# A change to a kernel

A Trainium2 kernel in Tile for eight cores. Each change is traced through the code before it is run; then its result is given, and at the end why.

## The inputs

From the reference program:

~~~python
kernel_name = 'mk_flamingo_gated_d1_seqx_r8_caec54'
~~~

The reference program's inputs, by name, type and shape, before any split over the cores:

~~~text
x: bfloat16 [4, 256, 256]
ctx_1024: bfloat16 [4, 256, 128]
fside_BxSx2_0: bfloat16 [4, 256, 2]
g_xattn: bfloat16 [1]
g_ffn: bfloat16 [1]
L0_xattn_Wq: bfloat16 [256, 256]
L0_xattn_Wkv: bfloat16 [128, 512]
L0_xattn_Wout: bfloat16 [256, 256]
L0_xattn_bout: bfloat16 [256]
L0_ffn_router_weight: bfloat16 [64, 256]
L0_ffn_gate_up_proj: bfloat16 [64, 256, 192]
L0_ffn_down_proj: bfloat16 [64, 96, 256]
~~~

## The kernel

This version passes the check below.

~~~python
import numpy as np
from contextlib import ExitStack
import concourse.bass as bass
import concourse.tile as tile
from concourse import mybir
BF16 = mybir.dt.bfloat16
F16 = mybir.dt.float16
F32 = mybir.dt.float32
ALU = mybir.AluOpType
ACTF = mybir.ActivationFunctionType
PSUM = bass.MemoryType.PSUM
N_CORES = 8
CS = (slice(0, 192), slice(192, 256))
GROUPS = [list(range(N_CORES))]
E, I, D = 64, 96, 256
CAP = 128.0
SHIFT = -5.0
TWO_PI = float(2 * np.pi) * (1 - 2e-7)
MAGIC = 12582912.0
def input_shard_spec():
    return {
        "x": (("core_a", "core_b"), "hbm", None),
        "ctx_1024": (("core_a", "core_b"), None, None),
        "fside_BxSx2_0": (("core_a", "core_b"), None, None),
    }
def _consts():
    upper = np.triu(np.ones((128, 128), np.float16), 1)
    hmask = ((np.arange(128)[:, None] // 8) % 4 == np.arange(4)[None, :]).astype(np.float16)
    p, c = np.arange(128)[:, None], np.arange(8)[None, :]
    after = ((p > c) & (p < 8)).astype(np.float16)
    own = (p == c).astype(np.float16)
    return np.concatenate([upper, np.repeat(hmask, 128, axis=1), after, own], axis=1)
def kernel(tc: tile.TileContext, ins: dict, outs: list) -> None:
    nc = tc.nc
    out = outs[0]
    x, ctx, pos = ins["x"], ins["ctx_1024"], ins["fside_BxSx2_0"]
    wq, wkv = ins["L0_xattn_Wq"], ins["L0_xattn_Wkv"]
    wout, bout = ins["L0_xattn_Wout"], ins["L0_xattn_bout"]
    rw, gu, dn = ins["L0_ffn_router_weight"], ins["L0_ffn_gate_up_proj"], ins["L0_ffn_down_proj"]
    V, A, G = nc.vector, nc.scalar, nc.gpsimd
    with ExitStack() as st:
        st.enter_context(tc.manual_schedule(engines={mybir.EngineType.Activation, mybir.EngineType.DVE, mybir.EngineType.PE}))
        cp = st.enter_context(tc.tile_pool(name="const", bufs=1))
        wk = st.enter_context(tc.tile_pool(name="work", bufs=1))
        pt = st.enter_context(tc.tile_pool(name="ps_t", bufs=2, space=PSUM))
        po = st.enter_context(tc.tile_pool(name="ps_o", bufs=1, space=PSUM))
        pos_sb = cp.tile([128, 2, 2], BF16, name="pos_sb")
        nc.sync.dma_start(out=pos_sb[:], in_=pos[0, :, :].rearrange("(k p) c -> p k c", p=128))
        x_sb = cp.tile([128, D], BF16, name="x_sb")
        nc.sync.dma_start(out=x_sb[:], in_=x[0, :, :])
        ctx_sb = cp.tile([128, 2, 128], BF16, name="ctx_sb")
        nc.sync.dma_start(out=ctx_sb[:], in_=ctx[0, :, :].rearrange("(k p) c -> p k c", p=128))
        wkv_sb = cp.tile([128, 512], BF16, name="wkv_sb")
        nc.sync.dma_start(out=wkv_sb[:], in_=wkv[:, :])
        wq_sb = cp.tile([128, 2, D], BF16, name="wq_sb")
        nc.sync.dma_start(out=wq_sb[:], in_=wq[:, :].rearrange("(p j) c -> p j c", j=2))
        cst = cp.tile([128, 656], F16, name="cst")
        cdram = nc.inline_tensor(_consts(), name="kconst")
        nc.sync.dma_start(out=cst[:], in_=cdram[:, :])
        gts = cp.tile([128, 2], BF16, name="gts")
        nc.sync.dma_start(out=gts[:, 0:1], in_=ins["g_xattn"][:].unsqueeze(0).to_broadcast([128, 1]))
        nc.sync.dma_start(out=gts[:, 1:2], in_=ins["g_ffn"][:].unsqueeze(0).to_broadcast([128, 1]))
        wo_sb = cp.tile([128, 2, D], BF16, name="wo_sb")
        rw_sb = cp.tile([64, D], BF16, name="rw_sb")
        bo_sb = cp.tile([1, D], BF16, name="bo_sb")
        nc.sync.dma_start(out=wo_sb[:], in_=wout[:, :].rearrange("(j p) c -> p j c", p=128))
        nc.sync.dma_start(out=rw_sb[:], in_=rw[:, :])
        nc.sync.dma_start(out=bo_sb[:], in_=bout[:].unsqueeze(0))
        gu_sb, dn_sb = [], []
        for c in range(16):
            es = slice(4 * c, 4 * c + 4)
            g_ = cp.tile([128, 4, 2, 192], BF16, name=f"gu{c}")
            nc.sync.dma_start(out=g_[:], in_=gu[es, :, :].rearrange("e (p j) f -> p e j f", j=2))
            gu_sb.append(g_)
        dnv = dn[:, :, :].rearrange("e i h -> (e i) h").rearrange("(b p) h -> p b h", p=128)
        held = []
        for c in range(24):
            d_ = cp.tile([128, 2, D], BF16, name=f"dn{c}")
            ld = nc.sync.dma_start(out=d_[:], in_=dnv[:, 2 * c:2 * c + 2, :])
            dn_sb.append(d_)
            held.append(ld)
        upper = cst[:, 0:128]
        hm_full = cst[:, 128:640].rearrange("p (h q) -> p h q", h=4)
        A.preload_act_table_set("silu_and_others")
        zt = cp.tile([128, 256], BF16, name="zt")
        V.memset(zt[:], 0.0)
        QB = cp.tile([128, 2, 16, 128], F16, name="QB")
        V.memset(QB[:, 0], 0.0)
        V.memset(QB[:, 1, 0:11], 0.0)
        pid_v = nc.snap(nc.vector.partition_id())
        idb = cp.tile([128, 128], BF16, name="idb")
        G.memset(idb[:], 1.0)
        G.affine_select(out=idb[:], in_=idb[:], pattern=[[-1, 128]], compare_op=ALU.is_equal, fill=0.0, base=0, channel_multiplier=1)
        idh = cp.tile([128, 128], F16, name="idh")
        G.tensor_copy(idh[:], idb[:])
        ident = idh[:]
        oneb = cp.tile([1, 128], BF16, name="oneb")
        G.memset(oneb[:], 1.0)
        tiny = cp.tile([1, 16, 9], BF16, name="tiny")
        G.memset(tiny[:], 0.0)
        G.memset(tiny[:, :, 8:9], 1e-20)
        vaug = cp.tile([128, 2, 32, 9], F16, name="vaug")
        G.memset(vaug[:], 1.0)
        ones = cp.tile([128, 128], F16, name="ones")
        G.memset(ones[:], 1.0)
        G.memset(QB[:, 1, 11:16], 0.0)
        ps = ExitStack()
        pbig = ps.enter_context(tc.tile_pool(name="ps_s", bufs=2, space=PSUM))
        wz = pbig.tile([128, 224], F32, name="wz", tag="s")
        def warm(n, wz=wz):
            for _ in range(n):
                nc.tensor.matmul(wz[:], lhsT=zt[:, 0:128], rhs=zt[:, 0:224], start=True, stop=True)
        warm(16)
        ang = wk.tile([128, 2, 2, 2, 2, 2], F32, name="ang")
        pb = pos_sb[:].unsqueeze(3).to_broadcast([128, 2, 2, 2])
        for h_, fr in ((0, 1.0), (1, 0.01)):
            V.tensor_scalar(ang[:, :, 0, :, h_], pb, fr / (2 * np.pi), 0.0, ALU.mult, ALU.add)
            V.tensor_scalar(ang[:, :, 1, :, h_], pb, fr / (2 * np.pi), 0.25, ALU.mult, ALU.add)
        angf = ang[:].rearrange("a b c d e f -> a (b c d e f)")
        kk = wk.tile([128, 32], F32, name="kk")
        V.tensor_scalar(kk[:], angf, MAGIC, MAGIC, ALU.add, ALU.subtract)
        V.tensor_tensor(kk[:], angf, kk[:], ALU.subtract)
        sc = wk.tile([128, 2, 2, 8], F16, name="sc")
        A.activation(sc[:].rearrange("a b c d -> a (b c d)"), kk[:], ACTF.Sin, scale=TWO_PI)
        A.preload_act_table_set("natural_log_exp_and_others")
        def rstd(mv, nm):
            rs = wk.tile([128, 1], F32, name=f"rs_{nm}")
            lv = wk.tile([128, 1], F32, name=f"lv_{nm}")
            A.activation(lv[:], mv[:, 1:2], ACTF.Ln, bias=1e-5)
            A.activation(rs[:], lv[:], ACTF.Exp, scale=-0.5)
            return rs
        wkr = cp.tile([128, D], BF16, name="wkr")
        wk5 = wkv_sb[:, 0:D].rearrange("p (c r) -> p c r", r=2)
        wkr5 = wkr[:].rearrange("p (c r) -> p c r", r=2)
        G.tensor_scalar(wkr5[:, :, 0], wk5[:, :, 1], -1.0, 0.0, ALU.mult, ALU.add)
        G.tensor_copy(wkr5[:, :, 1], wk5[:, :, 0])
        wqr = cp.tile([128, 2, D], BF16, name="wqr")
        wq5 = wq_sb[:].rearrange("p j (c r) -> p (j c) r", r=2)
        wqr5 = wqr[:].rearrange("p j (c r) -> p (j c) r", r=2)
        G.tensor_scalar(wqr5[:, :, 0], wq5[:, :, 1], -1.0, 0.0, ALU.mult, ALU.add)
        G.tensor_copy(wqr5[:, :, 1], wq5[:, :, 0])
        st1 = wk.tile([128, 6], F32, name="st1")
        V.bn_stats(st1[:], x_sb[:])
        scx = wk.tile([128, 3, 2, 16, 8], F16, name="scx")
        V.tensor_copy(
            scx[:, 0:2].rearrange("p t s h d -> p (t s) h d"),
            sc[:].rearrange("p t s d -> p (t s) d").unsqueeze(2).to_broadcast([128, 4, 16, 8]))
        mv1 = wk.tile([128, 2], F32, name="mv1")
        V.bn_aggr(mv1[:], st1[:])
        xc = wk.tile([128, D], F16, name="xc")
        V.tensor_scalar(xc[:], x_sb[:], mv1[:, 0:1], None, ALU.subtract)
        rs1 = rstd(mv1, "1")
        pu = ps.enter_context(tc.tile_pool(name="ps_u", bufs=1, space=PSUM))
        cT_ps = pt.tile([128, 2, 128], BF16, name="cT_ps", tag="t")
        for k in range(2):
            nc.tensor.transpose(cT_ps[:, k, :], ctx_sb[:, k, :], idb[:])
        rp = cp.tile([128, 3, 2, 128], F16, name="rp")
        rpk_ps = pu.tile([128, 2, 2, 128], F16, name="rpk_ps", tag="u")
        for t in range(2):
            for s in range(2):
                nc.tensor.transpose(rpk_ps[:, t, s, :], scx[:, t, s].rearrange("p h d -> p (h d)"), ident)
        cT = cp.tile([128, 256], BF16, name="cT")
        V.tensor_copy(cT[:], cT_ps[:].rearrange("p k c -> p (k c)"))
        xT_ps = pt.tile([128, 2, 128], F16, name="xT_ps", tag="t")
        xcv = xc[:].rearrange("t (p j) -> t p j", j=2)
        for j in range(2):
            nc.tensor.transpose(xT_ps[:, j, :], xcv[:, :, j], ident)
        V.tensor_copy(rp[:, 0:2], rpk_ps[:])
        xT = wk.tile([128, 2, 128], F16, name="xT")
        V.tensor_copy(xT[:], xT_ps[:])
        scf = sc[:].rearrange("p t s d -> p t (s d)")
        V.tensor_scalar(scx[:, 2], scf[:, bass.ds(pid_v % 2, 1), :].rearrange("p t (s d) -> p (t s) d", d=8).unsqueeze(2).to_broadcast([128, 2, 16, 8]), rs1[:], None, ALU.mult)
        warm(0)
        kT = cp.tile([128, 2, 2, 128], F16, name="kT")
        qT = wk.tile([128, 2, 128], F16, name="qT")
        def k_mm(m):
            kps = pt.tile([128, 2, 2, 128], F32, name="kps", tag="t")
            for r_, w_ in ((0, wkr), (1, wkv_sb)):
                nc.tensor.matmul(kps[:, r_].rearrange("p t q -> p (t q)"), lhsT=w_[:, m * 128:(m + 1) * 128], rhs=cT[:], start=True, stop=True)
            return kps
        def k_mul(kps):
            kab = wk.tile([128, 2, 2, 128], F32, name="kab", tag="kab", bufs=2)
            V.tensor_tensor(kab[:], kps[:], rp[:, 0:2].rearrange("p t s q -> p s t q"), ALU.mult)
            return kab
        def k_add(m, kab, eng=V):
            eng.tensor_tensor(kT[:, m], kab[:, 0], kab[:, 1], ALU.add)
        def q_mul(qps):
            qab = wk.tile([128, 2, 128], F32, name="qab", tag="qab", bufs=2)
            V.tensor_tensor(qab[:], qps[:], rp[:, 2], ALU.mult)
            return qab
        def q_add(m, qab):
            V.tensor_tensor(qT[:, m], qab[:, 0], qab[:, 1], ALU.add)
        def q_mm(m):
            qps = pt.tile([128, 2, 128], F32, name="qps", tag="t")
            for r_, w_ in ((0, wqr), (1, wq_sb)):
                for j in range(2):
                    nc.tensor.matmul(qps[:, r_, :], lhsT=w_[:, j, m * 128:(m + 1) * 128], rhs=xT[:, j, :], start=(j == 0), stop=(j == 1))
            return qps
        def q_block(m, g, h0=0, h1=4):
            gs = slice(32 * g, 32 * g + 32)
            V.tensor_tensor(QB[gs, m, 4 * g + h0:4 * g + h1, :], qT[gs, m:m + 1, :].to_broadcast([32, h1 - h0, 128]), hm_full[gs, h0:h1], ALU.mult)
        kps = k_mm(0)
        vps = pu.tile([128, 2, 256], F32, name="vps", tag="u")
        for k in range(2):
            nc.tensor.matmul(vps[:, k, :], lhsT=cT[:, k * 128:(k + 1) * 128], rhs=wkv_sb[:, 256:512], start=True, stop=True)
        rpq_ps = pbig.tile([128, 2, 128], F16, name="rpq_ps", tag="s")
        for s in range(2):
            nc.tensor.transpose(rpq_ps[:, s, :], scx[:, 2, s].rearrange("p h d -> p (h d)"), ident)
        A.copy(rp[:, 2], rpq_ps[:])
        for k in range(2):
            A.copy(vaug[:, k, :, 0:8], vps[:, k, :].rearrange("p (h d) -> p h d", d=8))
        eg = wk.tile([128, 2], F32, name="eg")
        A.activation(eg[:], gts[:], ACTF.Exp, scale=2.0)
        qps = q_mm(0)
        warm(2)
        k_add(0, k_mul(kps), G)
        kps = k_mm(1)
        q_add(0, q_mul(qps))
        warm(1)
        qps = q_mm(1)
        wc = wk.tile([128, 2, D + 1], F32, name="wc")
        bc = wk.tile([1, D + 1], F32, name="bc")
        whl = cp.tile([128, 2, 2, D + 1], F16, name="whl")
        bhl = cp.tile([1, 2, D + 1], F16, name="bhl")
        junk = wk.tile([128, D], BF16, name="junk")
        for j in range(2):
            A.activation(junk[:], wo_sb[:, j, :], ACTF.Copy, scale=1.0 / D, accum_out=wc[:, j, D:D + 1])
        A.activation(junk[0:1], bo_sb[:], ACTF.Copy, scale=1.0 / D, accum_out=bc[:, D:D + 1])
        for j in range(2):
            G.tensor_scalar(wc[:, j, 0:D], wo_sb[:, j, :], wc[:, j, D:D + 1], 0.0, ALU.subtract, ALU.add)
        G.tensor_scalar(bc[:, 0:D], bo_sb[:], bc[:, D:D + 1], 0.0, ALU.subtract, ALU.add)
        for src, hi, lo in ((wc[:], whl[:, 0], whl[:, 1]), (bc[:], bhl[:, 0], bhl[:, 1])):
            G.tensor_copy(hi, src)
            G.tensor_tensor(lo, src, hi, ALU.subtract)
        xc32 = cp.tile([128, D], F32, name="xc32")
        G.tensor_scalar(xc32[:], x_sb[:], mv1[:, 0:1], 0.0, ALU.subtract, ALU.add)
        for h_ in (0, 2):
            q_block(0, 0, h_, h_ + 2)
        own = cp.tile([8, 128], F16, name="own")
        after = cp.tile([8, 1], F32, name="after")
        rT = cp.tile([128, 2, 64], BF16, name="rT")
        tg = cp.tile([128, 2], F32, name="tg")
        flag = cp.tile([1, 1], mybir.dt.int32, name="flag")
        def run(safe, ps, pbig, pu):
            ops = [pu.tile([128, 16, 9], F32, name="ops0", tag="u")]
            oat = lambda h: (ops[0], h) if h < 16 else (ops[1], h - 16) if h < 24 else (ops[2], h - 24)
            SCALE = float(1.0 / np.sqrt(np.float32(8)))
            rec = wk.tile([128, 32, 1], F32, name="rec")
            a32 = wk.tile([128, 32, 8], F32, name="a32")
            ahl = wk.tile([128, 2, 32, 8], F16, name="ahl")
            aT0 = wk.tile([128, 2, 128], F16, name="aT0")
            aT1 = [wk.tile([128, 128], F16, name=f"aT1{i_}") for i_ in range(2)]
            aT = [[aT0[:, 0, :], aT0[:, 1, :]], [aT1[0][:], aT1[1][:]]]
            def scores_fast(n):
                m, g = divmod(n, 4)
                sps = pbig.tile([128, 2, 512], F32, name="sps", tag="s")
                w = 2 if n == 0 else 4
                for h_ in range(0, 4, w):
                    for kt in range(2):
                        nc.tensor.matmul(sps[:, kt, 128 * h_:128 * (h_ + w)], lhsT=kT[:, m, kt, :], rhs=QB[:, m, 4 * g + h_:4 * g + h_ + w].rearrange("p h q -> p (h q)"), start=True, stop=True)
                pT = wk.tile([128, 2, 4, 128], F16, name="pT", tag="pT", bufs=3)
                A.activation(pT[:].rearrange("p k h q -> p k (h q)"), sps[:], ACTF.Exp, scale=SCALE, bias=SHIFT, saturate=True)
                return pT
            scores = scores_fast
            def scores_safe(n):
                m, g = divmod(n, 4)
                sps = pbig.tile([128, 2, 512], F32, name="sps", tag="s")
                for kt in range(2):
                    nc.tensor.matmul(sps[:, kt, :], lhsT=kT[:, m, kt, :], rhs=QB[:, m, 4 * g:4 * g + 4].rearrange("p h q -> p (h q)"), start=True, stop=True)
                ss = wk.tile([128, 2, 512], F32, name="ss")
                V.tensor_copy(ss[:], sps[:])
                mx = wk.tile([128, 1, 512], F32, name="mx")
                V.tensor_tensor(mx[:, 0], ss[:, 0], ss[:, 1], ALU.max)
                G.partition_all_reduce(mx[:, 0], mx[:, 0], 128, bass.bass_isa.ReduceOp.max)
                V.tensor_tensor(ss[:], ss[:], mx[:].to_broadcast([128, 2, 512]), ALU.subtract)
                pT = wk.tile([128, 2, 4, 128], F16, name="pT", tag="pT", bufs=3)
                A.activation(pT[:].rearrange("p k h q -> p k (h q)"), ss[:], ACTF.Exp, scale=SCALE)
                return pT
            if safe:
                A.preload_act_table_set("natural_log_exp_and_others")
                scores = scores_safe
            def pv(n, pT):
                if n in (0, 4, 6):
                    o_, nh = oat(4 * n)[0], (16, 8, 8)[(0, 4, 6).index(n)]
                    nc.tensor.matmul(o_[:].rearrange("p h d -> p (h d)"), lhsT=oneb[:], rhs=tiny[:, 0:nh].rearrange("p h d -> p (h d)"), start=True, stop=False)
                for h in range(4):
                    for kt in range(2):
                        nc.tensor.matmul(oat(4 * n + h)[0][:, oat(4 * n + h)[1], :], lhsT=pT[:, kt, h, :], rhs=vaug[:, kt, 4 * n + h, :], start=False, stop=(n in (3, 5, 7) and h == 3 and kt == 1))
            def norm(h0, h1):
                hm, n = slice(h0, h1), h1 - h0
                o_ = oat(h0)[0][:, oat(h0)[1]:oat(h0)[1] + n, :]
                V.reciprocal(rec[:, hm], o_[:, :, 8:9])
                V.tensor_tensor(ahl[:, 0, hm], o_[:, :, 0:8], rec[:, hm].to_broadcast([128, n, 8]), ALU.mult)
                V.tensor_tensor(a32[:, hm], o_[:, :, 0:8], rec[:, hm].to_broadcast([128, n, 8]), ALU.mult)
                V.tensor_tensor(ahl[:, 1, hm], a32[:, hm], ahl[:, 0, hm], ALU.subtract)
            def attn_T(m, lohi, cp_, dst):
                hm = slice(16 * m, 16 * m + 16)
                aT_ps = pt.tile([128, len(lohi), 128], F16, name="aT_ps", tag="t")
                for k, i_ in enumerate(lohi):
                    nc.tensor.transpose(aT_ps[:, k, :], ahl[:, i_, hm].rearrange("t h d -> t (h d)"), ident)
                cp_(dst.rearrange("p (k t) -> p k t", t=128), aT_ps[:])
            def attn_out(m, i_):
                for w_ in range(2 - i_):
                    nc.tensor.matmul(xo_ps[:], lhsT=aT[m][i_], rhs=whl[:, w_, m, :], start=(m == i_ == w_ == 0), stop=(m == 1 and i_ == 1))
            pTs = [scores(0)]
            if not safe:
                q_block(0, 1)
            pTs.append(scores(1))
            if not safe:
                kab = k_mul(kps)
                q_block(0, 2)
                qab = q_mul(qps)
                q_block(0, 3)
                k_add(1, kab)
                q_add(1, qab)
                for g in range(4):
                    q_block(1, g)
                V.tensor_copy(own[:], cst[0:8, bass.ds(pid_v + 648, 1)].to_broadcast([8, 128]))
                V.tensor_copy(after[:], cst[0:8, bass.ds(pid_v + 640, 1)])
            ops.append(po.tile([128, 8, 9], F32, name="ops1", tag="o"))
            for n in range(8):
                if n + 2 < 8:
                    pTs.append(scores(n + 2))
                if n == 5:
                    attn_T(0, (0, 1), V.tensor_copy, aT0[:].rearrange("p k t -> p (k t)"))
                if n == 7:
                    wz2 = pbig.tile([128, 224], F32, name="wz2", tag="s")
                    warm(4, wz2)
                pv(n, pTs[n])
                if n == 2 and not safe:
                    rT_ps = pt.tile([128, 2, 64], BF16, name="rT_ps", tag="t")
                    rwv = rw_sb[:].rearrange("e (p j) -> e p j", j=2)
                    for j in range(2):
                        nc.tensor.transpose(rT_ps[:, j, :], rwv[:, :, j], idb[0:64, 0:64])
                    V.tensor_copy(rT[:], rT_ps[:])
                if n == 3:
                    norm(0, 16)
                    if not safe:
                        V.tensor_scalar(eg[:], eg[:], 1.0, None, ALU.add)
                        V.reciprocal(eg[:], eg[:])
                        V.tensor_scalar(tg[:], eg[:], -2.0, 1.0, ALU.mult, ALU.add)
                if n == 5:
                    norm(16, 24)
                    ops.append(pu.tile([128, 8, 9], F32, name="ops2", tag="u"))
            xo_ps = po.tile([128, D + 1], F32, name="xo_ps", tag="o")
            attn_out(0, 0)
            norm(24, 32)
            for i_ in range(2):
                nc.tensor.matmul(xo_ps[:], lhsT=ones[0:1, :], rhs=bhl[:, i_, :], start=False, stop=False)
            attn_T(1, (0,), A.copy, aT[1][0])
            attn_out(0, 1)
            warm(1, wz2)
            attn_T(1, (1,), V.tensor_copy, aT[1][1])
            attn_out(1, 0)
            attn_out(1, 1)
            warm(5, wz2)
            xh = wk.tile([128, D], F16, name="xh")
            for j in range(2):
                V.scalar_tensor_tensor(xh[:, j::2], xo_ps[:, j:D:2], tg[:, 0:1], xc32[:, j::2], ALU.mult, ALU.add)
            sq = wk.tile([128, D], BF16, name="sq")
            ssq, lv2, rs2 = (wk.tile([128, 1], F32, name=n_) for n_ in ("ssq", "lv2", "rs2"))
            A.activation(sq[:], xh[:], ACTF.Square, accum_out=ssq[:])
            A.activation(lv2[:], ssq[:], ACTF.Ln, scale=1.0 / D, bias=1e-5)
            A.activation(rs2[:], lv2[:], ACTF.Exp, scale=-0.5)
            A.preload_act_table_set("silu_and_others")
            xhT, xlT = ([cp.tile([128, 128], F16, name=f"{n_}{j}") for j in range(2)] for n_ in ("xhT", "xlT"))
            def tr(src, dst):
                sv = src[:].rearrange("t (p j) -> t p j", j=2)
                t_ps = [pt.tile([128, 128], F16, name="t_ps", tag="t") for _ in range(2)]
                for j in range(2):
                    nc.tensor.transpose(t_ps[j][:], sv[:, :, j], ident)
                for j in range(2):
                    V.tensor_copy(dst[j][:], t_ps[j][:])
            tr(xh, xhT)
            x1c = cp.tile([128, D], F32, name="x1c")
            V.scalar_tensor_tensor(x1c[:], xo_ps[:, 0:D], tg[:, 0:1], xc32[:], ALU.mult, ALU.add)
            mn2 = wk.tile([128, 1], F32, name="mn2")
            V.scalar_tensor_tensor(mn2[:], xo_ps[:, D:D + 1], tg[:, 0:1], mv1[:, 0:1], ALU.mult, ALU.add)
            maskx = wk.tile([128, E + 32], F16, name="maskx")
            bad = wk.tile([128, 2, 32], F16, name="bad")
            G.tensor_scalar(bad[:, 0], rec[:, :, 0], 16.0, 0.0, ALU.is_gt, ALU.add)
            G.tensor_scalar(bad[:, 1], rec[:, :, 0], 1.0 / 60000.0, 0.0, ALU.is_lt, ALU.add)
            G.tensor_tensor(maskx[:, E:E + 32], bad[:, 0], bad[:, 1], ALU.add)
            mask = maskx[:, 0:E]
            xl = wk.tile([128, D], F16, name="xl")
            V.tensor_tensor(xl[:], x1c[:], xh[:], ALU.subtract)
            ps.close()
            pgs = ExitStack()
            pg = pgs.enter_context(tc.tile_pool(name="ps_g", bufs=5, space=PSUM))
            hu, hT = [], []
            def gate_up(c):
                gp = po.tile([128, 2, 192], F32, name="gp5", tag="o") if c == 5 else pg.tile([128, 2, 192], F32, name="gp", tag="g")
                for j in range(2):
                    nc.tensor.matmul(gp[:], lhsT=xhT[j][:], rhs=gu_sb[c // 2][:, 2 * (c % 2):2 * (c % 2) + 2, j, :], start=(j == 0), stop=(j == 1))
                sg = wk.tile([128, 2, 96], F16, name="sg", tag="sg", bufs=4)
                A.activation(sg[:], gp[:, :, 0:96], ACTF.Silu, scale=rs2[:])
                if c % 2 == 0:
                    hu.append(wk.tile([128, 4, 96], F16, name=f"hu{c // 2}"))
                return gp, sg
            def glu(c, gs_):
                gp, sg = gs_
                V.tensor_tensor(hu[c // 2][:, 2 * (c % 2):2 * (c % 2) + 2, :], gp[:, :, 96:192], sg[:], ALU.mult)
            hws = {}
            def gate(k):
                h_ = wk.tile([128, 4, 96], F16, name="hw", tag="hw", bufs=8)
                eng = G if k % 2 and k < 15 else V
                eng.tensor_tensor(h_[:], hu[k][:], wg[:, 4 * k:4 * k + 4].unsqueeze(2).to_broadcast([128, 4, 96]), ALU.mult)
                hws[k] = h_
            def turn(k):
                t_ps = pt.tile([128, 3, 128], F16, name="hT_ps", tag="t")
                hf_ = hws.pop(k)[:].rearrange("p e f -> p (e f)")
                for b in range(3):
                    nc.tensor.transpose(t_ps[:, b, :], hf_[:, 128 * b:128 * b + 128], ident)
                o_ = wk.tile([128, 3, 128], F16, name=f"hT{k}")
                A.copy(o_[:], t_ps[:])
                hT.append(o_)
            ys = [po.tile([128, 192], F32, name="y0_ps", tag="o")]
            def down(k, hf):
                cs = CS[hf]
                for b in range(3):
                    t = 3 * k + b
                    nc.tensor.matmul(ys[hf][:], lhsT=hT[k][:, b, :], rhs=dn_sb[t // 2][:, t % 2, cs], start=(t == 0), stop=(t == 47))
            q = [gate_up(0), gate_up(1), gate_up(2)]
            tr(xl, xlT)
            q.append(gate_up(3))
            lg_ps = pt.tile([128, E], F32, name="lg_ps", tag="t")
            i_ = 0
            for t_ in (xhT, xlT):
                for j in range(2):
                    nc.tensor.matmul(lg_ps[:], lhsT=t_[j][:], rhs=rT[:, j, :], start=(i_ == 0), stop=(i_ == 3))
                    i_ += 1
            q.append(gate_up(4))
            lg = wk.tile([128, E], F32, name="lg")
            glu(0, q[0])
            V.tensor_copy(lg[:], lg_ps[:])
            top = wk.tile([128, 8], F32, name="top")
            glu(1, q[1])
            V.max(top[:], lg[:])
            glu(2, q[2])
            rep = wk.tile([128, E], F32, name="rep")
            V.match_replace(rep[:], top[:], lg[:], -3.0e38)
            glu(3, q[3])
            V.tensor_tensor(mask, rep[:], lg[:], ALU.not_equal)
            glu(4, q[4])
            LAG = 20
            ng = 0
            wg = wk.tile([128, E], F16, name="wg")
            hrs, nmx, den, rden = (wk.tile([128, 1], F32, name=n_) for n_ in ("hrs", "nmx", "den", "rden"))
            th, th1, ex, w1 = (wk.tile([128, E], F32, name=n_) for n_ in ("th", "th1", "ex", "w1"))
            for c in range(5, 32):
                g_ = gate_up(c)
                if c == 8:
                    cn_ps = pt.tile([8, E + 32], F32, name="cn_ps", tag="t")
                    nc.tensor.matmul(cn_ps[:], lhsT=ones[:, 0:8], rhs=maskx[:], start=True, stop=True)
                    mine = wk.tile([8, E + 32], F16, name="mine")
                    V.tensor_scalar(mine[:, 0:E], cn_ps[:, 0:E], after[:], None, ALU.mult)
                    i_ = V.tensor_copy(mine[:, E:E + 32], cn_ps[:, E:E + 32])
                    if not safe:
                        for ld in held:
                            tc.add_manual_dep(ld.ins, i_.ins.name, mybir.DependencyInfo(mybir.DependencyClass.Sync, mybir.DependencyReason.DATA), reason="counts first")
                    every = wk.tile([8, 8, E + 32], F16, name="every")
                    with tc.collective(replica_groups=GROUPS, shared_outs=[every[:]], sems=1) as cc:
                        (recv,) = cc.sems
                        cc.remote_dma_broadcast_einops(every[:], mine[:], remote_sem=recv, repeat="R p f -> S p R f")
                        cc.wait_inc(recv, 16, acquire=[every[:]])
                    esum = wk.tile([8, 4, E + 32], F16, name="esum")
                    G.tensor_tensor(esum[:], every[:, 0:4], every[:, 4:8], ALU.add)
                    for w in (2, 1):
                        G.tensor_tensor(esum[:, 0:w], esum[:, 0:w], esum[:, w:2 * w], ALU.add)
                if c < 31:
                    glu(c, g_)
                else:
                    for e in range(2):
                        V.scalar_tensor_tensor(h15[:, 2 + e], g_[0][:, e, 96:192], wl[:, e:e + 1], g_[1][:, e], ALU.mult, ALU.mult)
                if c == 5:
                    G.tensor_scalar(hrs[:], rs2[:], 0.5, 0.0, ALU.mult, ALU.add)
                if c == 6:
                    G.tensor_scalar(nmx[:], top[:, 0:1], hrs[:], -1.0, ALU.mult, ALU.mult)
                if c == 7:
                    A.activation(th[:], lg[:], ACTF.Tanh, bias=nmx[:], scale=hrs[:])
                if c == 8:
                    G.tensor_scalar(th1[:], th[:], -1.0, 1.0, ALU.mult, ALU.add)
                if c == 9:
                    V.reciprocal(th1[:], th1[:])
                if c == 10:
                    V.scalar_tensor_tensor(th1[:], th[:], 1.0, th1[:], ALU.add, ALU.mult)
                if c == 11:
                    V.scalar_tensor_tensor(ex[:], th1[:], 1.0, mask, ALU.mult, ALU.mult, accum_out=den[:])
                if c == 12:
                    V.reciprocal(rden[:], den[:])
                if c == 13:
                    G.tensor_scalar(w1[:], ex[:], rden[:], rs2[:], ALU.mult, ALU.mult)
                if c == 18:
                    pos_ps = pt.tile([128, E], F32, name="pos_ps", tag="t")
                    nc.tensor.matmul(pos_ps[:], lhsT=upper, rhs=mask, start=True, stop=False)
                    nc.tensor.matmul(pos_ps[:], lhsT=own[:], rhs=esum[:, 0, 0:E], start=False, stop=True)
                    V.scalar_tensor_tensor(wg[:], pos_ps[:], CAP, w1[:], ALU.is_lt, ALU.mult)
                if c == 22:
                    wl = wk.tile([128, 2], F32, name="wl")
                    V.tensor_copy(wl[:], wg[:, 62:64])
                if c == 30:
                    h15 = wk.tile([128, 4, 96], F16, name="h15")
                    G.tensor_tensor(h15[:, 0:2], hu[15][:, 0:2], wg[:, 60:62].unsqueeze(2).to_broadcast([128, 2, 96]), ALU.mult)
                    hws[15] = h15
                if c == 24:
                    x1 = cp.tile([128, D], F32, name="x1")
                    G.tensor_scalar(x1[:], x1c[:], mn2[:], 0.0, ALU.add, ALU.add)
                if c == 25 and not safe:
                    fsum = wk.tile([1, 1], F32, name="fsum")
                    V.tensor_reduce(fsum[:], esum[0:1, 0, E:E + 32], mybir.AxisListType.X, ALU.add)
                    V.tensor_copy(flag[:], fsum[:])
                for _ in range(2):
                    if c >= 18 and 2 * ng + 1 <= c and ng <= c - 13 and ng < 15:
                        gate(ng)
                        ng += 1
                if c >= LAG:
                    turn(c - LAG)
                if c >= LAG + 2:
                    down(c - LAG - 2, 0)
            ys.append(pg.tile([128, 64], F32, name="y1_ps", tag="g"))
            turn(12)
            down(10, 0)
            turn(13)
            down(11, 0)
            turn(14)
            down(12, 0)
            turn(15)
            down(13, 0)
            down(14, 0)
            down(15, 0)
            for k in range(16):
                down(k, 1)
            allo = cp.tile([128, 8, D], BF16, name="allo")
            ov = out[:, :, :].rearrange("b s d -> (b s) d").rearrange("(r p) d -> p r d", p=128)
            with tc.collective(replica_groups=GROUPS, shared_outs=[allo[:]], sems=1) as cc:
                (recv,) = cc.sems
                inc = 0
                for hf in range(2):
                    cs = CS[hf]
                    om = wk.tile([128, CS[hf].stop - CS[hf].start], BF16, name=f"om{hf}")
                    V.scalar_tensor_tensor(om[:], ys[hf][:], tg[:, 1:2], x1[:, cs], ALU.mult, ALU.add)
                    inc += cc.remote_dma_broadcast_einops(allo[:, :, cs], om[:], remote_sem=recv, repeat="R p f -> S p R f")
                cc.wait_inc(recv, inc, acquire=[allo[:]])
            nc.sync.dma_start(out=ov[:, :, :], in_=allo[:])
            pgs.close()
        run(False, ps, pbig, pu)
        redo = nc.values_load(flag[:], min_val=0, max_val=65536, skip_runtime_bounds_check_because="a count of at most 8 x 32 x 128 rows")
        with tc.If(redo != 0, preferred_fallthrough_block=False):
            ps = ExitStack()
            pbig = ps.enter_context(tc.tile_pool(name="ps_s2", bufs=2, space=PSUM))
            pu = ps.enter_context(tc.tile_pool(name="ps_u2", bufs=1, space=PSUM))
            run(True, ps, pbig, pu)
~~~

## The check

Each version is built for the chip and then run in the instruction-level simulator with its race detector on. The run must end, and the outputs must be finite and agree with the reference within bounds. A version can fail by a data race, a semaphore race, a deadlock, NaN or inf, wrong values, a read of memory that it has not written, or a refusal by the build. The simulator fills memory that was never written with NaN and refuses most reads of bytes that still belong to an earlier tile. Tile gives a tile its slot at its first write; tiles of one tag take their slots in the order in which the code first writes them, while other ready work may be reordered; a deadlock over slots is found when the kernel is built.

## Change 1, to the kernel above

~~~diff
--- before.py
+++ after.py
@@ -402,7 +402,7 @@
                 V.tensor_tensor(hu[c // 2][:, 2 * (c % 2):2 * (c % 2) + 2, :], gp[:, :, 96:192], sg[:], ALU.mult)
             hws = {}
             def gate(k):
-                h_ = wk.tile([128, 4, 96], F16, name="hw", tag="hw", bufs=8)
+                h_ = wk.tile([128, 4, 96], F16, name="hw", tag="hw", bufs=12)
                 eng = G if k % 2 and k < 15 else V
                 eng.tensor_tensor(h_[:], hu[k][:], wg[:, 4 * k:4 * k + 4].unsqueeze(2).to_broadcast([128, 4, 96]), ALU.mult)
                 hws[k] = h_
@@ -442,12 +442,17 @@
             glu(3, q[3])
             V.tensor_tensor(mask, rep[:], lg[:], ALU.not_equal)
             glu(4, q[4])
-            LAG = 20
+            LAG = 23
             ng = 0
             wg = wk.tile([128, E], F16, name="wg")
             hrs, nmx, den, rden = (wk.tile([128, 1], F32, name=n_) for n_ in ("hrs", "nmx", "den", "rden"))
             th, th1, ex, w1 = (wk.tile([128, E], F32, name=n_) for n_ in ("th", "th1", "ex", "w1"))
             for c in range(5, 32):
+                if c == 20:
+                    pos_ps = pt.tile([128, E], F32, name="pos_ps", tag="t")
+                    nc.tensor.matmul(pos_ps[:], lhsT=upper, rhs=mask, start=True, stop=False)
+                    nc.tensor.matmul(pos_ps[:], lhsT=own[:], rhs=esum[:, 0, 0:E], start=False, stop=True)
+                    V.scalar_tensor_tensor(wg[:], pos_ps[:], CAP, w1[:], ALU.is_lt, ALU.mult)
                 g_ = gate_up(c)
                 if c == 8:
                     cn_ps = pt.tile([8, E + 32], F32, name="cn_ps", tag="t")
@@ -467,6 +472,10 @@
                     G.tensor_tensor(esum[:], every[:, 0:4], every[:, 4:8], ALU.add)
                     for w in (2, 1):
                         G.tensor_tensor(esum[:, 0:w], esum[:, 0:w], esum[:, w:2 * w], ALU.add)
+                for _ in range(2):
+                    if c >= 20 and 2 * ng + 1 <= c and ng <= c - 13 and ng < 15:
+                        gate(ng)
+                        ng += 1
                 if c < 31:
                     glu(c, g_)
                 else:
@@ -490,11 +499,6 @@
                     V.reciprocal(rden[:], den[:])
                 if c == 13:
                     G.tensor_scalar(w1[:], ex[:], rden[:], rs2[:], ALU.mult, ALU.mult)
-                if c == 18:
-                    pos_ps = pt.tile([128, E], F32, name="pos_ps", tag="t")
-                    nc.tensor.matmul(pos_ps[:], lhsT=upper, rhs=mask, start=True, stop=False)
-                    nc.tensor.matmul(pos_ps[:], lhsT=own[:], rhs=esum[:, 0, 0:E], start=False, stop=True)
-                    V.scalar_tensor_tensor(wg[:], pos_ps[:], CAP, w1[:], ALU.is_lt, ALU.mult)
                 if c == 22:
                     wl = wk.tile([128, 2], F32, name="wl")
                     V.tensor_copy(wl[:], wg[:, 62:64])
@@ -509,23 +513,14 @@
                     fsum = wk.tile([1, 1], F32, name="fsum")
                     V.tensor_reduce(fsum[:], esum[0:1, 0, E:E + 32], mybir.AxisListType.X, ALU.add)
                     V.tensor_copy(flag[:], fsum[:])
-                for _ in range(2):
-                    if c >= 18 and 2 * ng + 1 <= c and ng <= c - 13 and ng < 15:
-                        gate(ng)
-                        ng += 1
                 if c >= LAG:
                     turn(c - LAG)
                 if c >= LAG + 2:
                     down(c - LAG - 2, 0)
             ys.append(pg.tile([128, 64], F32, name="y1_ps", tag="g"))
-            turn(12)
-            down(10, 0)
-            turn(13)
-            down(11, 0)
-            turn(14)
-            down(12, 0)
-            turn(15)
-            down(13, 0)
+            for k in range(32 - LAG, 16):
+                turn(k)
+                down(k - 2, 0)
             down(14, 0)
             down(15, 0)
             for k in range(16):
~~~

### Trace

1. The diff, hunk by hunk.
 - `gate`: tag "hw" in pool `wk` goes from `bufs=8` to `bufs=12`; a tile is [128, 4, 96] F16, 768 bytes per partition.
 - `LAG` goes from 20 to 23; it drives `turn`, `down` and, now, the tail loop.
 - The `pos_ps` block (PSUM tag "t", `esum`, `own`, `wg`) moves from late in trip 18 to the top of trip 20, before `gate_up(20)`.
 - The gate loop, with threshold 20 instead of 18, moves from after the glu and routing lines to before `glu(c, g_)`. It reads `hu[ng]` and `wg` and writes "hw".
 - The two old blocks go.
 - The unrolled tail becomes `for k in range(32 - LAG, 16): turn(k); down(k - 2, 0)`.

2. Is there room for 12 slots? The growth is 4 × 768 = 3072 bytes. The large items per partition are `gu` 49152, `dn` 24576, `hu` 12288, `hT` 12288, "hw" 9216, `QB` 8192 and `pT` 6144. All the rest is in tiles of 4 KiB or less each, roughly 50 KB altogether. The total is near 170 KB, and the Trainium skill's SBUF page gives about 208 KiB usable. There is no space refusal.

3. Are turn and down indices covered exactly once? In the loop `turn(c - 23)` for c = 23..31 gives 0..8. `down(c - 25, 0)` for c = 25..31 gives 0..6. The tail has `range(9, 16)`: `turn` 9..15 and `down` 7..13, then the kept `down(14, 0)` and `down(15, 0)`. Each `down(k)` follows `turn(k)`, which appends `hT[k]`. The counts close, including `start=(t == 0)` and `stop=(t == 47)`.

4. Does the moved `wg` block have its producers? `mask` is written before the loop, `esum` in trip 8, `own` in the first run, and `w1` at `if c == 13`. All come earlier than trip 20. `wg` is written at the top of trip 20, before the first gate. Its later readers are `wl` at c = 22 and `h15` at c = 30. The operands are those of the old block: PSUM `pos_ps` as one input and SBUF `w1` as the other on VectorE. This closes.

5. Could PE block on `esum` while VectorE needs PE? In trip 20 PE does `pos_ps`, then `gate_up(20)`. VectorE does the `wg` instruction, then V gates, then `glu(20)`. `pos_ps` uses tag "t" with two slots, whose previous tiles are `lg_ps` and `cn_ps`, both consumed by trip 8. The exchange that feeds `esum` needs `mine`, written in trip 8, and nothing of trip 20. The "g" ring holds 5 tiles and `gate_up(20)` needs a slot freed by a glu earlier in VectorE order. No cycle appears.

6. Which gates run in which trip? The condition is `c >= 20 and 2 * ng + 1 <= c and ng <= c - 13 and ng < 15`, twice per trip.
 - c = 20: gates 0, 1 (1 ≤ 20, 3 ≤ 20).
 - c = 21: 2, 3. c = 22: 4, 5. c = 23: 6, 7.
 - c = 24: 8 (17 ≤ 24), 9 (19 ≤ 24; 9 ≤ 11).
 - c = 25: 10 (21 ≤ 25), 11 (23 ≤ 25; 11 ≤ 12).
 - c = 26: 12 (25 ≤ 26; 12 ≤ 13); the second try has ng = 13, 27 ≤ 26 false.
 - c = 27: 13 (27 ≤ 27; 13 ≤ 14); then 29 ≤ 27 false.
 - c = 28: 29 ≤ 28 false.
 - c = 29: 14 (29 ≤ 29; 14 ≤ 16); then ng = 15 stops.
 Gate 15 is replaced by `h15`, put in `hws[15]` at c = 30. All of 0..14 are issued.

7. Do the "hw" slots cycle? Gates 0..11 fill the 12 slots by c = 25. Gate 12 at c = 26 reuses the slot of gate 0, read by `turn(0)` at c = 23. Gate 13 needs `turn(1)` (c = 24) and gate 14 needs `turn(2)` (c = 25). All those turns come earlier in the code. `turn` needs gates of earlier or equal trips: `turn(8)` at c = 31, gate 8 at c = 24. No slot deadlock.

8. Are the bytes of `hu[ng]` written before `gate(ng)` reads them? `gate(k)` reads the whole of `hu[k][:]`. The writers are `glu(c, gs_)` into `hu[c // 2][:, 2 * (c % 2):2 * (c % 2) + 2, :]`: the even trip fills experts 0:2 and the odd trip 2k + 1 fills 2:4. The test `2 * ng + 1 <= c` admits equality. That was sufficient with the gate loop after `glu(c, g_)`; now the loop stands before it.
 - Gates 0..11 have 2k + 1 < c (for k = 11, 23 < 25), so both halves are written.
 - Gate 12 at c = 26: `glu(25)` was in trip 25, so it is safe.
 - Gate 13 at c = 27: `glu(26)` has written `hu[13][:, 0:2, :]`, but `glu(27)` comes after the gate in this same trip. The read of `hu[13][:, 2:4, :]` precedes its only write.
 - Gate 14 at c = 29: likewise, `hu[14][:, 2:4, :]` awaits `glu(29)`.

9. Could scheduling repair that? Tile derives dependencies from the traced order. `gate(13)` is traced first, so `glu(27)` is recorded as a write after that read and waits for it. GpSimd carries gate 13 (`k % 2 and k < 15`) and is free to be reordered, but not across this recorded edge. Gate 14 is on VectorE, whose order is held by `manual_schedule`, with `glu(29)` behind it. So the order is fixed and is not a data race.

10. What do those bytes hold? Each `hu{c // 2}` is created once per run under its own name, and its slot is taken at the first write, by `glu(26)` for `hu13`. Nothing else in the first run writes experts 2:4 of that tile, so the bytes hold no valid data: the simulator's NaN fill, or another tile's content. The first run is unconditional, so the read happens on every core. If let through, NaN times `wg` passes to `turn(13)`, `down(13, ...)` and `om`, and so to every output row.

11. Remaining places. At c = 31 the branch with `h15` and `wl` is unchanged, and `wl` at c = 22 follows `wg`. The y1 tile on tag "g" comes after the loop as before. No semaphore or collective line changes.

12. Weighing: space, PSUM slots, PE order and the tail all close. One fault is certain on every schedule: at c = 27, `gate(13)` reads half of `hu[13]` before `glu(27)` writes it, and gate 14 repeats it at c = 29. NaN in the outputs would only be its consequence. The forecast is a failure met first as a read of memory not yet written.

Verdict before the run: it reads memory that it has not written, or goes out of bounds (chance of passing: 3 in 100).

### Result

The version read memory that it had not written, or went out of bounds.

~~~text
concourse.bass_interp.WorkerFailure: Worker process crashed during simulation: 1 (exit code 1), 2 (exit code 1), 3 (exit code 1), 4 (exit code 1), 5 (exit code 1), 6 (exit code 1), 7 (exit code 1), 8 (exit code 1)
Worker 1 raised RuntimeError: Attempt to read data for sbuf tensor hu13_867 (id: 197) accessed memory that's partially uninitialized
(The other workers' errors are in this exception's `raised`, and on stderr.)
~~~

## Why change 1 failed

Another version passed the same check. Against the failing version:

~~~diff
--- before.py
+++ after.py
@@ -472,10 +472,6 @@
                     G.tensor_tensor(esum[:], every[:, 0:4], every[:, 4:8], ALU.add)
                     for w in (2, 1):
                         G.tensor_tensor(esum[:, 0:w], esum[:, 0:w], esum[:, w:2 * w], ALU.add)
-                for _ in range(2):
-                    if c >= 20 and 2 * ng + 1 <= c and ng <= c - 13 and ng < 15:
-                        gate(ng)
-                        ng += 1
                 if c < 31:
                     glu(c, g_)
                 else:
@@ -513,6 +509,10 @@
                     fsum = wk.tile([1, 1], F32, name="fsum")
                     V.tensor_reduce(fsum[:], esum[0:1, 0, E:E + 32], mybir.AxisListType.X, ALU.add)
                     V.tensor_copy(flag[:], fsum[:])
+                for _ in range(2):
+                    if c >= 20 and 2 * ng + 1 <= c and ng <= c - 13 and ng < 15:
+                        gate(ng)
+                        ng += 1
                 if c >= LAG:
                     turn(c - LAG)
                 if c >= LAG + 2:
~~~

The gate loop admits `2 * ng + 1 <= c`. Equality is allowed, so it relies on `glu(c, g_)` of the same trip having been traced already. `gate(k)` reads all of `hu[k][:]`, whose experts 2:4 are written only by `glu(2 * k + 1, ...)`. The change put the loop ahead of `glu(c, g_)`.

Gates 0 to 12 run with `2 * ng + 1` below `c`. At c = 27 gate 13 meets 27 <= 27: `glu(26)` has filled `hu[13]`, experts 0:2, and `glu(27)` comes after the gate. The message names `hu13` as "partially uninitialized", which fits that unwritten half. Gate 14 at c = 29 would do the same (not run).

The deciding rule is Tile's: a dependency follows traced order, so the late `glu(27)` becomes a write after the read and cannot supply it.

Both hunks of the repair act together: one drops the early loop, the other puts it back after the glu lines. That cures the order; the condition is the same. In the original kernel the same position protected the same test `2 * ng + 1 <= c`; only the threshold on c was 18 instead of 20.

A chip would be harmed too: the gate would multiply whatever bytes lay there by `wg`, and `turn(13)` and `down(13, 0)` would carry them into the output. That follows from the code and was not run.

The trace in hindsight. Step 8 decided it: equality in `2 * ng + 1 <= c`, with the loop now before `glu(c, g_)`, at c = 27. Recounted, step 6's schedule holds: gates 0 to 11 by c = 25, gate 12 at 26, 13 at 27, none at 28, 14 at 29. The tail holds (turns 9 to 15, downs 7 to 13), as does the growth of 3072 bytes.



The result settles step 10's alternative of NaN fill or another tile's content: the message says uninitialized. It agrees with step 9 in that no race is reported, though the run stopped at the read and so does not prove that step. The second fault, gate 14, is absent from the passing version, where `glu(29)` precedes it. Step 2's "roughly 50 KB" was an estimate, and space was not what failed.

To carry over. When a consumer loop is moved across its producer within a trip, recheck any guard that admits equality with the trip index, and run the last trips by hand: early trips with slack can hide that the guard relied on the old position.
